# A change to a kernel

A Trainium2 kernel in raw Bass. Each change is traced through the code before it is run; then its result is given, and at the end why.

## The inputs

The reference program's inputs, by name, type and shape:

~~~text
x: float32 [4096, 128]
adj: float32 [4096, 4096]
L0_gnn_h0: float32 [4096, 128]
L0_gnn_a: float32 [256, 1]
L0_gnn_temp: float32 [5]
L0_ffn_gamma: float32 [128]
L0_ffn_beta: float32 [128]
L0_ffn_Wr: float32 [128, 8]
L0_ffn_br: float32 [8]
L0_ffn_W1: float32 [8, 128, 256]
L0_ffn_b1: float32 [8, 256]
L0_ffn_W2: float32 [8, 256, 128]
L0_ffn_b2: float32 [8, 128]
~~~

## The kernel

This version passes the check below. Parts that the changes do not touch are left out, as marked.

~~~python
from contextlib import ExitStack
import concourse.bass as bass
from concourse import mybir
P = 128
N = 4096
F = 128
T = N // P
SB = 4
W = SB * P
S = T // SB
CH = 4
JB = 2 * CH
B = T // JB
E = 8
H = 256
HH = H // P
EPS = 1e-5
THRESH = 1e-6
HEADROOM = 60.0
VS = 512.0
QS = 2.0 ** -60
F32 = mybir.dt.float32
BF16 = mybir.dt.bfloat16
F16 = mybir.dt.float16
U8 = mybir.dt.uint8
U32 = mybir.dt.uint32
ALU = mybir.AluOpType
ACT = mybir.ActivationFunctionType
X = mybir.AxisListType.X
def program(nc, x, adj, h0, a, temp, gamma, beta, Wr, br, W1, b1, W2, b2, out):
    with ExitStack() as ctx:
        def sb(name, shape, dt=F32):
            return ctx.enter_context(nc.sbuf_tensor(name, shape, dt))
        def sem(name):
            return ctx.enter_context(nc.semaphore(name))
        ds = bass.ds
        XG = 4
        NG = T // SB
        feat_dram = nc.dram_tensor("feat_dram", (N, F), F32, kind="Internal").ap()
        thr_dram = nc.dram_tensor("thr_dram", (T, P), F32, kind="Internal").ap()
        edges = sb("edges", [P, T * N], U8)
        stage = sb("stage", [P, 4096])
        nat = sb("nat", [P, 2048])
        thr = sb("thr", [P, 2, W])
        v = sb("v", [P, 2, T, 2 * F], F16)
        sq = sb("sq", [P, T, 2, 6], BF16)
        ring = sb("ring", [P, 2, 4, W], BF16)
        t1 = sb("t1", [P, SB, 2 * F])
        xs = sb("xs", [P, SB, F])
        colmean = sb("colmean", [P, F])
        identb = sb("identb", [P, P], BF16)
        ident = sb("ident", [P, P])
        mean = sb("mean", [P, T])
# ... lines 54 to 62 left out
        loc = sb("loc", [P, 16, SB])
        small = sb("small", [P, 6, 8])
        acol = sb("acol", [P, 2])
        xn = edges[:, 28 * N:32 * N].bitcast(F32).rearrange("p (t d) -> p t d", d=F)
        xnt = edges[:, 24 * N:28 * N].bitcast(F32)
        pro = edges[:, 20 * N:24 * N].bitcast(F32)
        pf = pro[:, 0:1024].rearrange("p (k t) -> p k t", t=T)
        gmax = pro[:, 1024:1026]
        nbias = pro[:, 1056:1088]
        thrT = pro[0:T, 1152:1280]
        stats = pro[:, 1280:1472].rearrange("p (t c) -> p t c", c=6)
        meanvar = pro[:, 1536:1600].rearrange("p (t c) -> p t c", c=2)
        adjc = stage[:].rearrange("p (c t w) -> p c t w", c=2, t=SB)
        natb = nat[:].bitcast(BF16).rearrange("p (c t w) -> p c t w", c=2, t=SB)
        feats = stage[:].rearrange("p (t d) -> p t d", d=F)
        w1s = stage[:, 0:2048].rearrange("p (e h) -> p e h", e=E)
        w2s = stage[:, 2048:4096].rearrange("p (e k d) -> p e k d", e=E, k=HH)
        hT = [nat[:, 0:1024].rearrange("p (k w) -> p k w", k=HH),
              sb("hT1", [P, HH, W])]
        x2 = sb("x2", [P, SB, F])
        ft = nat[:, 1024:1536].rearrange("p (t d) -> p t d", d=F)
        h0s = nat[:, 1536:2048].rearrange("p (t d) -> p t d", d=F)
        xnT = thr[:, 0, :]
        prod = thr[:, 1, :]
        wrs = sb("wrs", [P, E])
        b2s = sb("b2s", [E, F])
        bcol = sb("bcol", [P, E, HH])
        gb = sb("gb", [P, 2])
        brb = sb("brb", [P, E])
        iota = sb("iota", [P, E])
        lg = sb("lg", [P, SB, E])
        top = sb("top", [P, SB, 8])
        tix = sb("tix", [P, SB, 8], U32)
        wf = sb("wf", [P, 2, SB, E])
        wT = thr[0:E, 1, :]
        bank = [ctx.enter_context(nc.psum_tensor(f"bank{i}", [P, 512], F32)) for i in range(8)]
        acc, sqb = bank[0:4], bank[4]
        tp = [bank[5], bank[6]]
        hb = [bank[5], bank[6]]
        yb = [bank[4], bank[7]]
        x_in = [sem(f"x_in{g}") for g in range(XG)]
        a_in, w_in = sem("a_in"), sem("w_in")
        const_done = sem("const_done")
        adj_in = [sem("adj_in0"), sem("adj_in1")]
        ln_done, sq_done = sem("ln_done"), sem("sq_done")
        norm_done = [sem("norm_dve"), sem("norm_act")]
        turned, copied = sem("turned"), [sem("copied_dve"), sem("copied_act")]
        hi_done = sem("hi_done")
        pro_dve, pro_act, pro_pe = sem("pro_dve"), sem("pro_act"), sem("pro_pe")
        thr_out, thr_in, thr_free = sem("thr_out"), sem("thr_in"), sem("thr_free")
        v_done = sem("v_done")
        gt_done, gt2_done, tp_done, code_done = sem("gt_done"), sem("gt2_done"), sem("tp_done"), sem("code_done")
        pos_ready, neg_ready, ring_free = sem("pos_ready"), sem("neg_ready"), sem("ring_free")
        scale_ready, evac_done, acc_free = sem("scale_ready"), sem("evac_done"), sem("acc_free")
        xs_in, feat_ready, feat_out = sem("xs_in"), sem("feat_ready"), sem("feat_out")
        sums_ready, inverse_ready = sem("sums_ready"), sem("inverse_ready")
        combined, rows_done = sem("combined"), sem("rows_done")
        f_in = [sem(f"f_in{k}") for k in range(3)]
        v2_done, weights_in = sem("v2_done"), sem("weights_in")
        mean_done = sem("mean_done")
        x2_in, ln2_var, ln2_sqrt, xn2_ready = sem("x2_in"), sem("ln2_var"), sem("ln2_sqrt"), sem("xn2_ready")
        xT_done, xT_ready, lg_done, gap_ready, gap_exp = (
            sem("xT_done"), sem("xT_ready"), sem("lg_done"), sem("gap_ready"), sem("gap_exp"))
        wf_ready, wT_done, wT_ready, b2_done, b2_added = (
            sem("wf_ready"), sem("wT_done"), sem("wT_ready"), sem("b2_done"), sem("b2_added"))
        h_done, h_ready, y_done, y_added = sem("h_done"), sem("h_ready"), sem("y_done"), sem("y_added")
        out_ready, out_done, x_used, x2_free = sem("out_ready"), sem("out_done"), sem("x_used"), sem("x2_free")
        adj_v = adj.rearrange("(t p) (k w) -> p t k w", p=P, w=CH * P)
        x_v = x.rearrange("(t p) d -> p t d", p=P)
        h0_v = h0.rearrange("(t p) d -> p t d", p=P)
        out_v = out.rearrange("(t p) d -> p t d", p=P)
        feat_v = feat_dram.rearrange("(t p) d -> p t d", p=P)
        RING = 4
        PAIRS = T // 2
        BP = JB // 2
        FG = (0, JB, T - SB, T)
        FE = 4
        def row(ap, n):
            return ap.rearrange("(o n) -> o n", o=1).to_broadcast([P, n])
        block = ctx.enter_context(nc.Block())
        @block.sync
        def _(sp):
# ... lines 145 to 151 left out
            def chunk(s, b, c):
                sp.dma_start(adjc[:, c], adj_v[:, ds(s * SB, SB), b * 2 + c, :]).then_inc(adj_in[c], 16)
            def next_chunks(s, b):
                for c in range(2):
                    sp.wait_ge(gt_done, s * (2 * B) + (2 * b + c - 1))
                    sp.wait_ge(gt2_done, s * (2 * B) + (2 * b + c - 1))
                    chunk(s, b, c)
            def thresholds(s):
                sp.dma_start(thr[:, 0, :].rearrange("p (t d) -> p t d", d=P),
                             thr_dram[ds(s * SB, SB), :].unsqueeze(0).to_broadcast([P, SB, P])
                             ).then_inc(thr_in, 16)
            def rows(s):
                sp.wait_ge(feat_out, s * 16 + 16)
                sp.dma_start(xs[:], x_v[:, ds(s * SB, SB), :]).then_inc(xs_in, 16)
            def store_features(s):
                sp.wait_ge(feat_ready, s + 1)
                sp.dma_start(feat_v[:, ds(s * SB, SB), :], xs[:]).then_inc(feat_out, 16)
            def superblock(s, first=False, last=False):
                if not first:
                    next_chunks(s, 0)
                    rows(s - 1)
                next_chunks(s, 1)
                if not last:
                    sp.wait_ge(thr_free, s + 1)
                    thresholds(s + 1)
                next_chunks(s, 2)
                next_chunks(s, 3)
                if not first:
                    store_features(s - 1)
            chunk(0, 0, 0)
            chunk(0, 0, 1)
            sp.wait_ge(pro_act, 1)
            sp.dma_start(thr_dram, thrT).then_inc(thr_out, 16)
            sp.wait_ge(thr_out, 16)
            thresholds(0)
            sp.sem_inc(feat_out, 16)
            superblock(0, first=True)
            with sp.Fori(1, S - 1, 1) as s:
                superblock(s)
            superblock(S - 1, last=True)
            rows(S - 1)
            sp.wait_ge(gt_done, 2 * B * S)
            sp.wait_ge(gt2_done, 2 * B * S)
            for k in range(2):
                sp.dma_start(feats[:, FG[k]:FG[k + 1]], feat_v[:, FG[k]:FG[k + 1]]).then_inc(f_in[k], 16)
            store_features(S - 1)
            sp.wait_ge(feat_out, 16 * S + 16)
            sp.dma_start(feats[:, FG[2]:T], feat_v[:, FG[2]:T]).then_inc(f_in[2], 16)
            sp.wait_ge(v2_done, PAIRS)
            sp.wait_ge(mean_done, 1)
            sp.dma_start(w1s, W1.rearrange("e d h -> d e h")).then_inc(weights_in, 16)
            sp.dma_start(w2s, W2.rearrange("e (k h) d -> h e k d", h=P)).then_inc(weights_in, 16)
            sp.sem_inc(x2_free, 1)
            with sp.Fori(0, S, 1) as s:
                sp.wait_ge(out_ready, s + 1)
                sp.dma_start(out_v[:, ds(s * SB, SB), :], x2[:]).then_inc(out_done, 16)
                sp.wait_ge(out_done, s * 16 + 16)
                sp.sem_inc(x2_free, 1)
            sp.wait_ge(out_done, 16 * S)
        raw = loc[:, 2:6].rearrange("p k t -> p (k t)")
        factors = raw.rearrange("p (t g) -> p t g", g=4)
        @block.gpsimd
        def _(pool):
            nc.gpsimd.memset(identb[:], 0.0)
            nc.gpsimd.memset(ident[:], 0.0)
            nc.gpsimd.memset(meancol[:], 1.0 / N)
            nc.gpsimd.iota(iota[:], [[1, E]], base=0, channel_multiplier=0,
                           allow_small_or_imprecise_dtypes=True)
            pool.drain()
            nc.gpsimd.affine_select(out=identb[:], in_=identb[:], compare_op=ALU.not_equal, fill=1.0,
                                    base=0, pattern=[[-1, P]], channel_multiplier=1)
            nc.gpsimd.affine_select(out=ident[:], in_=ident[:], compare_op=ALU.not_equal, fill=1.0,
                                    base=0, pattern=[[-1, P]], channel_multiplier=1)
            pool.drain().then_inc(const_done, 1)
            pool.dma_start(wrs[:], Wr).then_inc(w_in, 16)
            pool.dma_start(b2s[:], b2).then_inc(w_in, 16)
            pool.dma_start(gb[:, 0:1], gamma.rearrange("(d o) -> d o", o=1)).then_inc(w_in, 16)
            pool.dma_start(gb[:, 1:2], beta.rearrange("(d o) -> d o", o=1)).then_inc(w_in, 16)
            pool.dma_start(brb[:], row(br, E)).then_inc(w_in, 16)
            with nc.allow_non_contiguous_dma(reason="8 KiB of biases, once"):
                pool.dma_start(bcol[:], b1.rearrange("e (k h) -> h e k", h=P)).then_inc(w_in, 16)
            pool.wait_ge(pro_dve, 1)
            nc.gpsimd.partition_all_reduce(gmax[:, 1:2], gmax[:, 0:1], P,
                                           bass.bass_isa.ReduceOp.max).then_inc(pro_dve, 1)
            def softmax_sums(s):
                sl = ds(s * SB, SB)
# ... lines 238 to 274 left out
            def features(s):
# ... lines 276 to 283 left out
                pool.drain()
                nc.gpsimd.tensor_tensor(xs[:], xs[:], mu, ALU.add)
                pool.drain()
                nc.gpsimd.tensor_scalar(t1[:, :, 0:F], xs[:], -THRESH, THRESH, ALU.max, ALU.min)
                pool.drain()
                nc.gpsimd.tensor_tensor(xs[:], xs[:], t1[:, :, 0:F], ALU.subtract).then_inc(feat_ready, 1)
                pool.drain().then_inc(rows_done, 1)
            def finish_rows(s):
                pool.wait_ge(combined, s + 1)
                softmax_sums(s)
                row_scales(s)
                features(s)
            pool.wait_ge(pro_dve, 4)
            with pool.Fori(0, S, 1) as s:
                finish_rows(s)
            def rows2(s):
                pool.dma_start(xs[:], x_v[:, ds(s * SB, SB), :]).then_inc(x2_in, 16)
                pool.dma_start(h0s, h0_v[:, ds(s * SB, SB), :]).then_inc(x2_in, 16)
                pool.dma_start(ft, feat_v[:, ds(s * SB, SB), :]).then_inc(x2_in, 16)
            pool.wait_ge(v2_done, PAIRS)
            rows2(0)
            with pool.Fori(1, S, 1) as s:
                pool.wait_ge(v2_done, PAIRS)
                pool.wait_ge(x_used, s)
                rows2(s)
        @block.scalar
        def _(act):
            act.wait_ge(ln_done, 1)
            nc.scalar.activation(rstd[:], meanvar[:, :, 1], ACT.Sqrt).then_inc(sq_done, 1)
            act.wait_ge(ln_done, 2)
            for g in range(1, NG, 2):
                for t in range(g * SB, (g + 1) * SB):
                    ins = nc.scalar.activation(xn[:, t], xn[:, t], ACT.Identity, scale=rstd[:, t:t + 1],
                                               bias=nbias[:, t:t + 1])
                ins.then_inc(norm_done[1], 1)
            for g in range(1, NG, 2):
                act.wait_ge(turned, g + 1)
                nc.scalar.activation(xnt[:, g * W:(g + 1) * W], bank[g % 7][:], ACT.Copy).then_inc(copied[1], 1)
            def edge_signs(c, landed):
                act.wait_ge(adj_in[c], landed)
                nc.scalar.activation(natb[:, c, 0:SB - 1], adjc[:, c, 0:SB - 1], ACT.Sign).then_inc(gt_done, 1)
            def positive_masks(s, jt, pair, p, coded=False):
                for q in range(2):
                    if not coded:
                        act.wait_ge(code_done, pair * 2 + (q + 1))
                    act.wait_ge(ring_free, pair * 2 + (q + 1))
                    nc.scalar.activation(ring[:, 0, (2 * p + q) % 4, :],
                                               edges[:, ds((jt + q) * N + s * W, W)], ACT.Relu,
                                               bias=kpow[:, 1, ds(jt + q, 1)], scale=kpow[:, 0, ds(jt + q, 1)]
                                         ).then_inc(pos_ready, 1)
            def evacuate(s, pairs, weights):
                if weights is row_weight:
                    act.wait_ge(rows_done, s + 1)
                act.wait_ge(ring_free, pairs * 2 + RING)
                for t in range(SB):
                    nc.scalar.activation(t1[:, t, :], acc[t][:, 0:2 * F], ACT.Copy,
                                         scale=weights(s, t)).then_inc(evac_done, 1)
            def row_weight(s, t):
                return wts[:, ds(s * SB + t, 1), 0]
            def row_scale(s, t):
                return cc[:, ds(s * SB + t, 1), 0]
            def high_parts(src, jt):
                for t, g in ((jt, 0), (jt, 1), (jt + 1, 0)):
                    ins = nc.scalar.activation(v[:, g, t, 0:F], src[:, t], ACT.Copy, scale=mant[:, g, t:t + 1])
                ins.then_inc(hi_done, 1)
            def step(s, b, prev=None, first=False, last=False):
                n = s * B + b
                edge_signs(1, n * 16 + 16)
                for p in range(BP):
                    if p == BP // 2 and not last:
                        edge_signs(0, n * 16 + 32)
                    if first:
                        high_parts(xn, b * JB + 2 * p)
                    positive_masks(s, b * JB + 2 * p, n * BP + p, p)
                    if prev is not None and p == 1:
                        evacuate(prev, s * PAIRS, row_weight)
            def superblock(s, first=False, last=False):
                step(s, 0, None if first else s - 1, first=first)
                for b in range(1, B):
                    step(s, b, first=first, last=last and b == B - 1)
            edge_signs(0, 16)
            act.wait_ge(pro_pe, 2)
            nc.scalar.activation(thrT, bank[3][0:T, 0:P], ACT.Copy).then_inc(pro_act, 1)
            act.wait_ge(a_in, 32)
            nc.scalar.activation(coe[:, 5:10], coe[:, 0:5], ACT.Exp, scale=-1.0).then_inc(pro_act, 1)
            act.wait_ge(pro_dve, 3)
            nc.scalar.activation(pf[:, 8:12], pf[:, 4:8], ACT.Exp).then_inc(pro_act, 1)
            act.wait_ge(pro_dve, 4)
            superblock(0, first=True)
            with act.Fori(1, S - 1, 1) as s:
                superblock(s)
            superblock(S - 1, last=True)
            evacuate(S - 1, S * PAIRS, row_weight)
            def gelu(s, e):
                for k in range(HH):
                    act.wait_ge(h_done, s * (E * HH) + (e * HH + k + 1))
                    if k == 0:
                        act.wait_ge(y_done, s * E + (e + 1))
                    nc.scalar.activation(hT[e % 2][:, k, :], hb[k][:], ACT.Gelu,
                                         bias=bcol[:, e, k:k + 1]).then_inc(h_ready, 1)
            def propagate(s, front, tail):
                for p in range(PAIRS):
                    if tail is not None and p < E - (FE - 1):
                        gelu(tail, FE - 1 + p)
                    if front is not None and p > PAIRS - FE:
                        gelu(front, p - (PAIRS - FE) - 1)
                    if front is None and tail is None:
                        if 2 * p in FG:
                            act.wait_ge(f_in[FG.index(2 * p)], 16)
                        high_parts(feats, 2 * p)
                    if s is not None:
                        positive_masks(s, 2 * p, (s + S) * PAIRS + p, p, coded=True)
                    if front is None:
                        continue
                    if p == 1:
                        evacuate(front, front * PAIRS + (S + 1) * PAIRS, row_scale)
                    if p == 5:
                        act.wait_ge(ln2_var, front + 1)
                        nc.scalar.activation(loc[:, 8, :], loc[:, 7, :], ACT.Sqrt).then_inc(ln2_sqrt, 1)
                    if p == 10:
                        act.wait_ge(gap_ready, front + 1)
                        nc.scalar.activation(small[:, 1, 0:SB], small[:, 0, 0:SB], ACT.Exp).then_inc(gap_exp, 1)
# ... lines 406 to 412 left out
        def _(dve):
            def bc(ap, n=T):
                return ap.unsqueeze(2).to_broadcast([P, n, F])
# ... lines 416 to 438 left out
            def edge_signs(c, landed):
                dve.wait_ge(adj_in[c], landed)
                nc.vector.tensor_scalar(natb[:, c, SB - 1], adjc[:, c, SB - 1], 0.0, None,
                                        ALU.is_gt).then_inc(gt2_done, 1)
# ... lines 443 to 447 left out
            nc.vector.tensor_scalar(pf[:, 3], pf[:, 1], -1.0, None, ALU.mult).then_inc(ln_done, 1)
            nc.vector.tensor_reduce(gmax[:, 0:1], pf[:, 2], X, ALU.max).then_inc(pro_dve, 1)
            nc.vector.tensor_copy(f2[:], pf[:, 2])
            dve.wait_ge(pro_act, 2)
# ... lines 452 to 502 left out
            dve.drain().then_inc(pro_dve, 1)
            def split(src, g, t0, n, scratch):
                nc.vector.tensor_tensor(scratch, src, bc(mant[:, g, t0:t0 + n], n), ALU.mult)
                dve.drain()
                nc.vector.tensor_copy(v[:, g, t0:t0 + n, 0:F], scratch)
                dve.drain()
                return nc.vector.tensor_tensor(v[:, g, t0:t0 + n, F:2 * F], scratch,
                                               v[:, g, t0:t0 + n, 0:F], ALU.subtract)
            def low_parts(src, jt, made):
                hi, lo = v[:, :, :, 0:F], v[:, :, :, F:2 * F]
                nc.vector.tensor_scalar(hi[:, 1, jt + 1], src[:, jt + 1], mant[:, 1, jt + 1:jt + 2], None, ALU.mult)
                dve.wait_ge(hi_done, made)
                for t, g in ((jt, 0), (jt, 1), (jt + 1, 0), (jt + 1, 1)):
                    if (t, g) == (jt + 1, 1):
                        dve.drain()
                    ins = nc.vector.scalar_tensor_tensor(lo[:, g, t], src[:, t], mant[:, g, t:t + 1],
                                                         hi[:, g, t], ALU.mult, ALU.subtract)
                return ins
            def codes(s, b, n, p):
                dve.wait_ge(tp_done, n * BP + (p + 1))
                for q in (2 * p, 2 * p + 1):
                    jt = b * JB + q
                    nc.vector.scalar_tensor_tensor(
                        edges[:, ds(jt * N + s * W, W)], thr[:, 1, :], f2[:, ds(jt, 1)],
                        tp[p % 2][:].bitcast(F16)[:, (q % 2) * W:(q % 2 + 1) * W], ALU.is_lt, ALU.add
                    ).then_inc(code_done, 1)
            def negative_masks(s, jt, pair, p, coded=False):
                for q in range(2):
                    dve.wait_ge(ring_free, pair * 2 + (q + 1))
                    if not coded:
                        dve.wait_ge(code_done, pair * 2 + (q + 1))
                    nc.vector.tensor_scalar(ring[:, 1, (2 * p + q) % 4, :],
                                                  edges[:, ds((jt + q) * N + s * W, W)], 2.0,
                                                  kpow[:, 2, ds(jt + q, 1)], ALU.is_equal, ALU.mult
                                            ).then_inc(neg_ready, 1)
            def combine(s, evacuated, weights):
                for t in range(SB):
                    dve.wait_ge(evac_done, evacuated + (t + 1))
                    nc.vector.scalar_tensor_tensor(t1[:, t, :], acc[t][:, 2 * F:4 * F], weights(s, t),
                                                   t1[:, t, :], ALU.mult, ALU.add).then_inc(acc_free, 1)
                return dve.drain()
            def read_squares(s):
                dve.wait_ge(rows_done, s)
                dve.wait_ge(ring_free, s * (2 * PAIRS) + RING)
                nc.vector.tensor_reduce(raw, sqb[:, 0:SB * 12].rearrange("p (g c) -> p g c", c=3), X, ALU.add)
                dve.drain()
            def invert_sums(s):
                dve.wait_ge(sums_ready, s + 1)
                nc.vector.reciprocal(loc[:, 8], loc[:, 7]).then_inc(inverse_ready, 1)
            def row_weight(s, t):
                return wts[:, ds(s * SB + t, 1), 2]
            def row_scale(s, t):
                return cc[:, ds(s * SB + t, 1), 1]
            def step(s, b, prev=None, first=False, last=False):
                n = s * B + b
                for p in range(BP):
                    if p == 0:
                        edge_signs(1, n * 16 + 16)
                    if p == BP // 2 and not last:
                        edge_signs(0, n * 16 + 32)
                    codes(s, b, n, p)
                    if first:
                        low_parts(xn, b * JB + 2 * p, b * BP + p + 1).then_inc(v_done, 1)
                    if p:
                        negative_masks(s, b * JB + 2 * (p - 1), n * BP + (p - 1), p - 1)
                    if prev is not None and p == 1:
                        read_squares(s)
                        combine(prev, prev * SB, row_weight).then_inc(combined, 1)
                    if prev is not None and p == 2:
                        invert_sums(prev)
                negative_masks(s, b * JB + 2 * (BP - 1), n * BP + (BP - 1), BP - 1)
            def superblock(s, first=False, last=False):
# ... lines 575 to 578 left out
                if first:
                    for b in range(1, B):
                        step(s, b, first=True)
                    return
                with dve.Fori(1, B - 1 if last else B, 1) as b:
                    step(s, b)
                if last:
                    step(s, B - 1, last=True)
            superblock(0, first=True)
            with dve.Fori(1, S - 1, 1) as s:
                superblock(s)
            superblock(S - 1, last=True)
            read_squares(S)
            combine(S - 1, (S - 1) * SB, row_weight).then_inc(combined, 1)
            dve.wait_ge(w_in, 96)
            def attended(s):
                sl = ds(s * SB, SB)
                nc.vector.tensor_copy(loc[:, 6], cc[:, sl, 2])
                nc.vector.tensor_scalar(loc[:, 2], rs[:, sl], coe[:, 1:2], coe[:, 10:11], ALU.mult, ALU.add)
                nc.vector.tensor_tensor(t1[:, :, 0:F], t1[:, :, 0:F], t1[:, :, F:2 * F], ALU.add)
                dve.drain()
                for t in range(SB):
                    nc.vector.scalar_tensor_tensor(t1[:, t, 0:F], colmean[:], loc[:, 6, t:t + 1],
                                                   t1[:, t, 0:F], ALU.mult, ALU.add)
                dve.drain()
                dve.wait_ge(x2_in, s * 48 + 48)
            def layer_rows(s):
                pu = t1[:, :, 0:F]
                nc.vector.scalar_tensor_tensor(ft, pu, coe[:, 8:9], ft, ALU.mult, ALU.add)
                nc.vector.scalar_tensor_tensor(xs[:], pu, coe[:, 1:2], xs[:], ALU.mult, ALU.add)
                dve.drain()
                nc.vector.scalar_tensor_tensor(xs[:], h0s, coe[:, 11:12], xs[:], ALU.mult, ALU.add)
                dve.drain()
                for t in range(SB):
                    nc.vector.scalar_tensor_tensor(xs[:, t, :], ft[:, t, :], loc[:, 2, t:t + 1], xs[:, t, :],
                                                   ALU.mult, ALU.add)
                dve.drain()
            def norm_stats():
                for t in range(SB):
                    nc.vector.bn_stats(small[:, 2 + t, 0:6], xs[:, t, :])
                dve.drain()
                for t in range(SB):
                    nc.vector.bn_aggr(loc[:, 9:11, t], small[:, 2 + t, 0:6])
                dve.drain()
                nc.vector.tensor_scalar(loc[:, 11], loc[:, 10], EPS, EPS, ALU.add, ALU.mult)
                dve.drain()
                nc.vector.tensor_tensor(loc[:, 7], loc[:, 11], loc[:, 10], ALU.add).then_inc(ln2_var, 1)
            def norm_rows(s):
                dve.wait_ge(ln2_sqrt, s + 1)
                nc.vector.reciprocal(loc[:, 12], loc[:, 8])
                dve.drain()
                for t in range(SB):
                    ins = nc.vector.tensor_scalar(t1[:, t, 0:F], xs[:, t, :], loc[:, 9, t:t + 1],
                                                  loc[:, 12, t:t + 1], ALU.subtract, ALU.mult)
                ins.then_inc(xn2_ready, 1)
            def norm_columns(s):
                dve.wait_ge(xT_done, s + 1)
                nc.vector.tensor_scalar(xnT, hb[0][:], gb[:, 0:1], gb[:, 1:2], ALU.mult, ALU.add).then_inc(xT_ready, 1)
            def two_largest(s):
                dve.wait_ge(lg_done, s + 1)
                nc.vector.tensor_tensor(lg[:], hb[1][:, 0:SB * E].rearrange("p (t e) -> p t e", e=E),
                                        brb[:].unsqueeze(1).to_broadcast([P, SB, E]), ALU.add)
                dve.drain()
                for t in range(SB):
                    nc.vector.max(top[:, t, :], lg[:, t, :])
                dve.drain()
                for t in range(SB):
                    nc.vector.max_index(tix[:, t, :], top[:, t, :], lg[:, t, :])
                nc.vector.tensor_tensor(small[:, 0, 0:SB], top[:, :, 1], top[:, :, 0], ALU.subtract).then_inc(gap_ready, 1)
                dve.drain()
                nc.vector.tensor_copy(top[:, :, 2:4], tix[:, :, 0:2])
            def expert_weights(s):
# ... lines 651 to 657 left out
                for t in range(SB):
                    for k in range(2):
                        nc.vector.tensor_scalar(wf[:, k, t, :], iota[:], top[:, t, 2 + k:3 + k],
                                                loc[:, 14 + k, t:t + 1], ALU.is_equal, ALU.mult)
                dve.drain()
                nc.vector.tensor_tensor(wf[:, 0], wf[:, 0], wf[:, 1], ALU.add).then_inc(wf_ready, 1)
            def expert_biases(s):
                dve.wait_ge(wT_done, s + 1)
                nc.vector.tensor_copy(wT, yb[1][0:E, :]).then_inc(wT_ready, 1)
                dve.wait_ge(b2_done, s + 1)
                dve.wait_ge(x2_free, s + 1)
                nc.vector.tensor_tensor(x2[:], xs[:], yb[0][:].rearrange("p (t d) -> p t d", d=F), ALU.add).then_inc(b2_added, 1)
                dve.drain().then_inc(x_used, 1)
            def add_expert(s, e):
                dve.wait_ge(y_done, s * E + (e + 3))
                if e == 0:
                    dve.wait_ge(b2_added, s + 1)
                else:
                    dve.wait_ge(y_added, s * E + (e + 1))
                for t in range(SB):
                    ins = nc.vector.scalar_tensor_tensor(
                        x2[:, t, :], yb[(e + 1) % 2][:, t * F:(t + 1) * F], wf[:, 0, t, e:e + 1],
                        x2[:, t, :], ALU.mult, ALU.add)
                ins.then_inc(y_added, 1)
            def propagate(s, front, tail):
                for p in range(PAIRS):
                    if front is None and tail is None:
                        if 2 * p in FG:
                            dve.wait_ge(f_in[FG.index(2 * p)], 16)
                        low_parts(feats, 2 * p, PAIRS + p + 1).then_inc(v2_done, 1)
                        if p == 2:
                            invert_sums(S - 1)
                    if s is not None:
                        negative_masks(s, 2 * p, (s + S) * PAIRS + p, p, coded=True)
                    if tail is not None and p < E - (FE - 2):
                        add_expert(tail, FE - 2 + p)
                        if FE - 2 + p == E - 1:
                            dve.drain().then_inc(out_ready, 1)
                    if front is None:
                        continue
                    if p == 1:
                        combine(front, (front + S) * SB, row_scale)
                    if p == 2:
                        attended(front)
                    if p == 3:
                        layer_rows(front)
                    if p == 4:
                        norm_stats()
                    if p == 5:
                        norm_rows(front)
                    if p == 7:
                        norm_columns(front)
                    if p == 9:
                        two_largest(front)
                    if p == 10:
                        expert_weights(front)
                    if p == 12:
                        expert_biases(front)
                    if p > PAIRS - FE + 1:
                        add_expert(front, p - (PAIRS - FE + 2))
            propagate(0, None, None)
            dve.wait_ge(mean_done, 1)
            nc.vector.tensor_copy(colmean[:], bank[7][:, 0:F])
            dve.drain()
            dve.wait_ge(w_in, 96)
            propagate(1, 0, None)
            with dve.Fori(2, S, 1) as s:
                propagate(s, s - 1, s - 2)
            propagate(None, S - 1, S - 2)
            propagate(None, None, S - 1)
        @block.tensor
        def _(pe):
            pe.sem_inc(ring_free, RING)
            pe.sem_inc(acc_free, SB)
            pe.sem_inc(rows_done, 1)
            pe.wait_ge(const_done, 1)
            for g in range(NG):
                pe.wait_ge(norm_done[g % 2], g // 2 + 1)
                if g >= 7:
                    pe.wait_ge(copied[(g - 7) % 2], (g - 7) // 2 + 1)
                for t in range(SB):
                    tr = nc.tensor.transpose(bank[g % 7][:, t * P:(t + 1) * P], xn[:, g * SB + t], ident[:])
                tr.then_inc(turned, 1)
            pe.wait_ge(a_in, 32)
            for t in range(T):
                g = t // SB
                if t % SB == 0:
                    pe.wait_ge(copied[g % 2], g // 2 + 1)
                mm = nc.tensor.matmul(bank[7][:, 2 * t:2 * t + 2], xnt[:, t * P:(t + 1) * P], acol[:],
                                      start=True, stop=True)
            mm.then_inc(pro_pe, 1)
            def turn(p, chunks):
                pe.wait_ge(gt_done, chunks)
                pe.wait_ge(gt2_done, chunks)
                for q in range(2):
                    for t in range(SB):
                        k = (2 * p + q) % CH
                        tr = nc.tensor.transpose(
                            tp[p % 2][:].bitcast(BF16)[:, q * W + t * P:q * W + (t + 1) * P],
                            natb[:, (p * 2) // CH % 2, t, k * P:(k + 1) * P], identb[:])
                tr.then_inc(tp_done, 1)
            def sums(s, jt, pair, p, first, squares, before=0):
                for q in range(2):
# ... lines 761 to 763 left out
                    for t in range(SB):
                        if lead:
                            pe.wait_ge(acc_free, s * SB + (before * SB + t + 1))
                        for g in range(2):
# ... lines 768 to 770 left out
                            if squares:
                                o = (t * 2 + g) * 6
                                mm = nc.tensor.matmul(sqb[:, o:o + 6], lhs, sq[:, ds(jt + q, 1), g, :],
                                                      start=lead and g == 0 and t == 0, stop=False,
                                                      skip_group_check=True)
                    mm.then_inc(ring_free, 1)
            def step(s, b, first=False, last=False):
                n = s * B + b
                for p in range(BP):
                    if p < BP - 2 or not last:
                        pe.wait_ge(code_done, (n * BP + p) * 2 + 2)
                        turn((p + 2) % BP, n * 2 + ((p + 2) // 2 + 1))
                    pe.wait_ge(v_done, b * BP + p + 1)
                    sums(s, b * JB + 2 * p, n * BP + p, p, first and p == 0, True)
            def superblock(s, last=False):
                step(s, 0, first=True)
                with pe.Fori(1, B - 1 if last else B, 1) as b:
                    step(s, b)
                if last:
                    step(s, B - 1, last=True)
            turn(0, 1)
            turn(1, 1)
            pe.wait_ge(ln_done, 3)
            nc.tensor.transpose(bank[3][0:T, 0:P], pf[:, 3], ident[:]).then_inc(pro_pe, 1)
            for t in range(T):
                mm = nc.tensor.matmul(bank[4][:, 0:F], meancol[:].to_broadcast([P, P]), xn[:, t], start=(t == 0), stop=(t == T - 1))
            mm.then_inc(pro_pe, 1)
            with pe.Fori(0, S - 1, 1) as s:
                superblock(s)
            superblock(S - 1, last=True)
            pe.sem_inc(y_done, 2)
            pe.sem_inc(y_added, 1)
            def rows_to_columns(s):
                pe.wait_ge(xn2_ready, s + 1)
                for t in range(SB):
                    tr = nc.tensor.transpose(hb[0][:, t * P:(t + 1) * P], t1[:, t, 0:F], ident[:])
                tr.then_inc(xT_done, 1)
            def logits(s):
                pe.wait_ge(xT_ready, s + 1)
                for t in range(SB):
                    mm = nc.tensor.matmul(hb[1][:, t * E:(t + 1) * E], xnT[:, t * P:(t + 1) * P], wrs[:],
                                          start=True, stop=True)
                mm.then_inc(lg_done, 1)
            def weights_to_columns(s):
                pe.wait_ge(wf_ready, s + 1)
                pe.wait_ge(y_added, s * E + 1)
                for t in range(SB):
                    tr = nc.tensor.transpose(yb[1][0:E, t * P:(t + 1) * P], wf[:, 0, t, :], ident[:])
                tr.then_inc(wT_done, 1)
            def expert_biases(s):
                pe.wait_ge(wT_ready, s + 1)
                for t in range(SB):
                    mm = nc.tensor.matmul(yb[0][:, t * F:(t + 1) * F], wT[:, t * P:(t + 1) * P], b2s[:],
                                          start=True, stop=True)
                mm.then_inc(b2_done, 1)
            def hidden(s, e):
                for k in range(HH):
                    if e == 0 and k:
                        pe.wait_ge(gap_ready, s + 1)
                    if e:
                        pe.wait_ge(h_ready, s * (E * HH) + (e * HH + k - 1))
                    nc.tensor.matmul(hb[k][:], w1s[:, e, k * P:(k + 1) * P], xnT,
                                     start=True, stop=True).then_inc(h_done, 1)
            def expert_rows(s, e):
                pe.wait_ge(h_ready, s * (E * HH) + (e * HH + 2))
                pe.wait_ge(y_added, s * E + max(e, 1))
                if e == 1:
                    pe.wait_ge(b2_added, s + 1)
                for t in range(SB):
                    for k in range(HH):
                        mm = nc.tensor.matmul(yb[(e + 1) % 2][:, t * F:(t + 1) * F],
                                              hT[e % 2][:, k, t * P:(t + 1) * P], w2s[:, e, k, :],
                                              start=(k == 0), stop=(k == HH - 1))
                mm.then_inc(y_done, 1)
            def propagate(s, front, tail):
                for p in range(PAIRS):
                    if s is not None:
                        if front is None:
                            pe.wait_ge(v2_done, p + 1)
                        sums(s, 2 * p, (s + S) * PAIRS + p, p, p == 0, False, S)
                        if front is None:
                            for t in (2 * p, 2 * p + 1):
                                mm = nc.tensor.matmul(bank[7][:, 0:F], meancol[:].to_broadcast([P, P]), feats[:, t],
                                                      start=(t == 0), stop=(t == T - 1))
                            if p == PAIRS - 1:
                                mm.then_inc(mean_done, 1)
                    if tail is not None and p < E - FE:
                        if FE + p + 1 < E:
                            hidden(tail, FE + p + 1)
                        expert_rows(tail, FE + p)
                    if front is None:
                        continue
                    if p == 5:
                        rows_to_columns(front)
                    if p == 7:
                        logits(front)
                    if p == 9:
                        hidden(front, 0)
                    if p == 10:
                        weights_to_columns(front)
                    if p == 11:
                        expert_biases(front)
                    if p >= PAIRS - FE:
                        hidden(front, p - (PAIRS - FE) + 1)
                        expert_rows(front, p - (PAIRS - FE))
            pe.wait_ge(w_in, 96)
            propagate(0, None, None)
            pe.wait_ge(weights_in, 32)
            propagate(1, 0, None)
            with pe.Fori(2, S, 1) as s:
                propagate(s, s - 1, s - 2)
            propagate(None, S - 1, S - 2)
            propagate(None, None, S - 1)
_INS = ["x", "adj", "L0_gnn_h0", "L0_gnn_a", "L0_gnn_temp", "L0_ffn_gamma", "L0_ffn_beta", "L0_ffn_Wr",
        "L0_ffn_br", "L0_ffn_W1", "L0_ffn_b1", "L0_ffn_W2", "L0_ffn_b2"]
def kernel(**inputs):
    import numpy as _np
    import concourse.bacc as _bacc
    from concourse import mybir as _mybir
    from concourse.bass_utils import run_bass_kernel_spmd as _run
    nc = _bacc.Bacc("TRN2", target_bir_lowering=False, num_devices=1, dynamic_dma_scratch_size=8192)
    arrays, args = {}, []
    for name in _INS:
        arr = _np.ascontiguousarray(inputs[name])
        arrays[f"in_{name}"] = arr
        args.append(nc.dram_tensor(f"in_{name}", arr.shape, _mybir.dt.from_np(arr.dtype), kind="ExternalInput").ap())
    args.append(nc.dram_tensor("out_x", (N, F), F32, kind="ExternalOutput").ap())
# ... lines 898 to 901 left out
~~~

## The check

Each version is built for the chip and then run in the instruction-level simulator with its race detector on. The run must end, and the outputs must be finite and agree with the reference within bounds. A version can fail by a data race, a semaphore race, a deadlock, NaN or inf, wrong values, a read of memory that it has not written, or a refusal by the build. The simulator fills memory that was never written with NaN and refuses most reads of bytes that still belong to an earlier tile.

## Change 1, to the kernel above

~~~diff
--- before.py
+++ after.py
@@ -75,10 +75,13 @@
         adjc = stage[:].rearrange("p (c t w) -> p c t w", c=2, t=SB)
         natb = nat[:].bitcast(BF16).rearrange("p (c t w) -> p c t w", c=2, t=SB)
         feats = stage[:].rearrange("p (t d) -> p t d", d=F)
-        w1s = stage[:, 0:2048].rearrange("p (e h) -> p e h", e=E)
+        w1 = stage[:, 0:2048].bitcast(F16).rearrange("p (k e h) -> p k e h", k=2, e=E)
         w2s = stage[:, 2048:4096].rearrange("p (e k d) -> p e k d", e=E, k=HH)
         hT = [nat[:, 0:1024].rearrange("p (k w) -> p k w", k=HH),
               sb("hT1", [P, HH, W])]
+        w1s = [part.rearrange("p k (e h) -> p (k e) h", h=H) for part in hT]
+        z = sb("z", [P, 2, W], F16)
+        bound = sb("bound", [P, 8])
         x2 = sb("x2", [P, SB, F])
         ft = nat[:, 1024:1536].rearrange("p (t d) -> p t d", d=F)
         h0s = nat[:, 1536:2048].rearrange("p (t d) -> p t d", d=F)
@@ -93,7 +96,7 @@
         lg = sb("lg", [P, SB, E])
         top = sb("top", [P, SB, 8])
         tix = sb("tix", [P, SB, 8], U32)
-        wf = sb("wf", [P, 2, SB, E])
+        wf = identb[:].bitcast(F32).rearrange("p (k t e) -> p k t e", k=2, t=SB)
         wT = thr[0:E, 1, :]
         bank = [ctx.enter_context(nc.psum_tensor(f"bank{i}", [P, 512], F32)) for i in range(8)]
         acc, sqb = bank[0:4], bank[4]
@@ -119,6 +122,7 @@
         combined, rows_done = sem("combined"), sem("rows_done")
         f_in = [sem(f"f_in{k}") for k in range(3)]
         v2_done, weights_in = sem("v2_done"), sem("weights_in")
+        w1_in, bounds_done, w1_split, z_ready = sem("w1_in"), sem("bounds_done"), sem("w1_split"), sem("z_ready")
         mean_done = sem("mean_done")
         x2_in, ln2_var, ln2_sqrt, xn2_ready = sem("x2_in"), sem("ln2_var"), sem("ln2_sqrt"), sem("xn2_ready")
         xT_done, xT_ready, lg_done, gap_ready, gap_exp = (
@@ -192,6 +196,9 @@
             rows(S - 1)
             sp.wait_ge(gt_done, 2 * B * S)
             sp.wait_ge(gt2_done, 2 * B * S)
+            sp.wait_ge(code_done, 2 * S * PAIRS)
+            for k in range(2):
+                sp.dma_start(w1s[k], W1[k * (E // 2):(k + 1) * (E // 2)].rearrange("e d h -> d e h")).then_inc(w1_in, 16)
             for k in range(2):
                 sp.dma_start(feats[:, FG[k]:FG[k + 1]], feat_v[:, FG[k]:FG[k + 1]]).then_inc(f_in[k], 16)
             store_features(S - 1)
@@ -199,7 +206,6 @@
             sp.dma_start(feats[:, FG[2]:T], feat_v[:, FG[2]:T]).then_inc(f_in[2], 16)
             sp.wait_ge(v2_done, PAIRS)
             sp.wait_ge(mean_done, 1)
-            sp.dma_start(w1s, W1.rearrange("e d h -> d e h")).then_inc(weights_in, 16)
             sp.dma_start(w2s, W2.rearrange("e (k h) d -> h e k d", h=P)).then_inc(weights_in, 16)
             sp.sem_inc(x2_free, 1)
             with sp.Fori(0, S, 1) as s:
@@ -296,6 +302,9 @@
             pool.wait_ge(pro_dve, 4)
             with pool.Fori(0, S, 1) as s:
                 finish_rows(s)
+            pool.wait_ge(bounds_done, 1)
+            nc.gpsimd.partition_all_reduce(bound[:, 2:4], bound[:, 0:2], P,
+                                           bass.bass_isa.ReduceOp.max).then_inc(bounds_done, 1)
             def rows2(s):
                 pool.dma_start(xs[:], x_v[:, ds(s * SB, SB), :]).then_inc(x2_in, 16)
                 pool.dma_start(h0s, h0_v[:, ds(s * SB, SB), :]).then_inc(x2_in, 16)
@@ -380,7 +389,8 @@
                     if k == 0:
                         act.wait_ge(y_done, s * E + (e + 1))
                     nc.scalar.activation(hT[e % 2][:, k, :], hb[k][:], ACT.Gelu,
-                                         bias=bcol[:, e, k:k + 1]).then_inc(h_ready, 1)
+                                         bias=bcol[:, e, k:k + 1],
+                                         scale=bound[:, 6:7]).then_inc(h_ready, 1)
             def propagate(s, front, tail):
                 for p in range(PAIRS):
                     if tail is not None and p < E - (FE - 1):
@@ -591,6 +601,48 @@
             read_squares(S)
             combine(S - 1, (S - 1) * SB, row_weight).then_inc(combined, 1)
             dve.wait_ge(w_in, 96)
+            def bounds():
+                dve.wait_ge(w1_in, 32)
+                dve.wait_ge(w_in, 96)
+                for k in range(2):
+                    part = w1s[k].rearrange("p e h -> p (e h)")
+                    nc.vector.tensor_reduce(loc[:, 0, k:k + 1], part, X, ALU.max)
+                    nc.vector.tensor_reduce(loc[:, 1, k:k + 1], part, X, ALU.min)
+                dve.drain()
+                nc.vector.tensor_scalar(loc[:, 1, 0:2], loc[:, 1, 0:2], -1.0, None, ALU.mult)
+                nc.vector.tensor_scalar(loc[:, 0, 2:4], gb[:], -1.0, None, ALU.mult)
+                dve.drain()
+                nc.vector.tensor_tensor(loc[:, 0, 0:2], loc[:, 0, 0:2], loc[:, 1, 0:2], ALU.max)
+                nc.vector.tensor_tensor(loc[:, 0, 2:4], loc[:, 0, 2:4], gb[:], ALU.max)
+                dve.drain()
+                nc.vector.tensor_tensor(bound[:, 0:1], loc[:, 0, 0:1], loc[:, 0, 1:2], ALU.max)
+                nc.vector.scalar_tensor_tensor(bound[:, 1:2], loc[:, 0, 2:3], 12.0, loc[:, 0, 3:4],
+                                               ALU.mult, ALU.add).then_inc(bounds_done, 1)
+            def scales():
+                dve.wait_ge(bounds_done, 2)
+                nc.vector.tensor_scalar(bound[:, 2:4], bound[:, 2:4], 1e-18, None, ALU.max)
+                dve.drain()
+                nc.vector.tensor_scalar(bound[:, 4:6].bitcast(U32), bound[:, 2:4].bitcast(U32), 0x7F800000, None,
+                                        ALU.bitwise_and)
+                dve.drain()
+                nc.vector.tensor_scalar(bound[:, 4:6], bound[:, 4:6], 2.0 ** -13, None, ALU.mult)
+                dve.drain()
+                nc.vector.reciprocal(bound[:, 2:4], bound[:, 4:6])
+                nc.vector.tensor_tensor(bound[:, 6:7], bound[:, 4:5], bound[:, 5:6], ALU.mult)
+                dve.drain()
+            def split_weights(q):
+                src = w1s[q // 2][:, q % 2 * 2:q % 2 * 2 + 2]
+                hi, lo = w1[:, 0, 2 * q:2 * q + 2], w1[:, 1, 2 * q:2 * q + 2]
+                nc.vector.tensor_scalar(hi, src, bound[:, 2:3], None, ALU.mult)
+                dve.drain()
+                nc.vector.scalar_tensor_tensor(lo, src, bound[:, 2:3], hi, ALU.mult,
+                                               ALU.subtract).then_inc(w1_split, 1)
+            def split_columns():
+                dve.drain()
+                nc.vector.tensor_scalar(z[:, 0], xnT, bound[:, 3:4], None, ALU.mult)
+                dve.drain()
+                nc.vector.scalar_tensor_tensor(z[:, 1], xnT, bound[:, 3:4], z[:, 0], ALU.mult,
+                                               ALU.subtract).then_inc(z_ready, 1)
             def attended(s):
                 sl = ds(s * SB, SB)
                 nc.vector.tensor_copy(loc[:, 6], cc[:, sl, 2])
@@ -687,6 +739,8 @@
                         low_parts(feats, 2 * p, PAIRS + p + 1).then_inc(v2_done, 1)
                         if p == 2:
                             invert_sums(S - 1)
+                        if p == 8:
+                            bounds()
                     if s is not None:
                         negative_masks(s, 2 * p, (s + S) * PAIRS + p, p, coded=True)
                     if tail is not None and p < E - (FE - 2):
@@ -705,8 +759,12 @@
                         norm_stats()
                     if p == 5:
                         norm_rows(front)
+                    if tail is None and s is not None and p >= 2 and p < 6:
+                        split_weights(p - 2)
                     if p == 7:
                         norm_columns(front)
+                    if p == 8:
+                        split_columns()
                     if p == 9:
                         two_largest(front)
                     if p == 10:
@@ -718,8 +776,7 @@
             propagate(0, None, None)
             dve.wait_ge(mean_done, 1)
             nc.vector.tensor_copy(colmean[:], bank[7][:, 0:F])
-            dve.drain()
-            dve.wait_ge(w_in, 96)
+            scales()
             propagate(1, 0, None)
             with dve.Fori(2, S, 1) as s:
                 propagate(s, s - 1, s - 2)
@@ -825,12 +882,17 @@
                 mm.then_inc(b2_done, 1)
             def hidden(s, e):
                 for k in range(HH):
+                    if e == 0 and k == 0:
+                        pe.wait_ge(w1_split, 4)
+                        pe.wait_ge(z_ready, s + 1)
                     if e == 0 and k:
                         pe.wait_ge(gap_ready, s + 1)
                     if e:
                         pe.wait_ge(h_ready, s * (E * HH) + (e * HH + k - 1))
-                    nc.tensor.matmul(hb[k][:], w1s[:, e, k * P:(k + 1) * P], xnT,
-                                     start=True, stop=True).then_inc(h_done, 1)
+                    for i, j in ((0, 0), (0, 1), (1, 0)):
+                        mm = nc.tensor.matmul(hb[k][:], w1[:, i, e, k * P:(k + 1) * P], z[:, j],
+                                              start=(i + j == 0), stop=(i == 1))
+                    mm.then_inc(h_done, 1)
             def expert_rows(s, e):
                 pe.wait_ge(h_ready, s * (E * HH) + (e * HH + 2))
                 pe.wait_ge(y_added, s * E + max(e, 1))
@@ -875,7 +937,7 @@
                         expert_rows(front, p - (PAIRS - FE))
             pe.wait_ge(w_in, 96)
             propagate(0, None, None)
-            pe.wait_ge(weights_in, 32)
+            pe.wait_ge(weights_in, 16)
             propagate(1, 0, None)
             with pe.Fori(2, S, 1) as s:
                 propagate(s, s - 1, s - 2)
~~~

### Trace

1. The diff, in order.
- Views: `w1` is stage[:, 0:2048] as F16 [P,2,8,256]; `w1s` becomes two FP32 views over `hT`; `z` [P,2,512] F16 and `bound` [P,8] are new.
- `wf` moves onto the bytes of `identb`.
- New semaphores: `w1_in`, `bounds_done`, `w1_split`, `z_ready`.
- SP: two W1 loads go before the `f_in` loads, after a new `code_done` wait; the old W1 load goes.
- Pool: a maximum of `bound[:, 0:2]` across partitions, after the row loop.
- ACT: gelu gets `scale=bound[:, 6:7]`.
- DVE: `bounds`, `scales`, `split_weights` and `split_columns` are added at p = 8, between the first two `propagate` calls, at p = 2..5 and at p = 8. A drain and a `w_in` wait are removed.
- PE: `hidden` issues three F16 matmuls and has two new waits; `weights_in` is awaited at 16.

2. Shapes. `w1`: 2048 floats are 4096 F16, and 2*8*256 = 4096. `w1s`: each part is [P,2,512], split into e=2, h=256. k has stride 512 and e has stride 256 with count 2, so (k e) merges to 4 experts of 256. W1[0:4] and W1[4:8] as d,e,h are [128,4,256], which match. `wf`: identb has 256 bytes per partition, 64 floats, and 2*4*8 = 64. `hT[1]` is the tensor object itself, not a `[:]` slice, when `.rearrange` is called on it; the language description writes `tensor.rearrange`, so nothing printed refuses it, but a small doubt stays.

3. Space. Printed tensors before the change: edges 131072, stage 16384, nat 8192, thr 4096, v 32768, sq 768, ring 4096, t1 4096, xs 2048, colmean 512, identb 256, ident 512, mean 128, loc 256, small 192, acol 8, hT1 4096, x2 2048, wrs 32, b2s 512, bcol 64, gb 8, brb 32, iota 32, lg, top and tix 384, wf 256. Sum 212848. Growth is 2048 + 32 - 256 = 1824, giving 214672. The Trainium skill's SBUF page gives 224 KiB active less the DMA scratch; the kernel asks for 8192 of scratch, leaving 221184. The remainder of 6512 must hold the tensors declared in the left-out lines 54 to 62. The names used from there (rstd, meancol, f2, kpow, mant, wts, cc, rs, coe) are per-tile tables, about 2 KiB at their visible indexing. The exact total cannot be formed, but it appears to fit.

4. Do the early W1 loads overwrite live data? w1s[0] is nat[:, 0:1024], which is natb with c = 0. Its writers are finished by `gt_done` and `gt2_done` at 2*B*S. Its readers are PE transposes. `codes` waits `tp_done` and then raises `code_done` twice per pair: B*BP = 16 pairs per superblock, so 2*S*PAIRS is the final value. `sp.wait_ge(code_done, 2 * S * PAIRS)` closes the reads. hT1 has no earlier user. `ft` and `h0s` lie at 1024 and above.

5. `w1_in`: two loads give 32, and `bounds` waits for 32, the full total, so no mixture of partial increments can satisfy it. `weights_in` now has one load, 16, and PE waits 16. PE learns of W1 through `w1_split`.

6. `bounds` writes loc rows 0 and 1 at p = 8 of `propagate(0, None, None)`. Is Pool possibly still in `finish_rows(S - 1)`? DVE has passed f_in[0] and f_in[1], which cover tiles 0..27; f_in[2], which depends on the last feature store, is awaited only at p = 14. `invert_sums(S - 1)` at p = 2 orders Pool only up to `sums_ready`. Thus Pool's later work is not ordered before `bounds`. Printed Pool names take rows 2..5 (`raw`, `factors`), and DVE exchanges rows 7 and 8 with it. Whether softmax_sums or row_scales touches rows 0 or 1 is in left-out lines 238 to 274 and is not guessed. No printed line shows a conflict; this stays the largest open risk.

7. Bound arithmetic. Row 0 gets two maxima, row 1 two minima, drained and negated; gb is negated into row 0, columns 2..3; a drain; then maxima. bound 0 is max|W1| and bound 1 is 12|gamma|+|beta|. A row of 128 normalised values cannot exceed sqrt(127) < 12, so bound 1 holds. The increment is on the last of two in-order DVE instructions. Pool waits 1, reduces over partitions, and raises to 2; DVE waits 2. There is no circular wait: DVE at p = 8 does not need Pool's later DMAs, and SP's `store_features` needs only `feat_ready`, raised before Pool blocks.

8. `scales`: the mask 0x7F800000 leaves the power of two. The skill's page on DVE operands says an immediate in raw-bit mode is a raw 32-bit pattern, and both views are U32. The value is also exact in FP32. Multiplication by 2^-13 makes the scaled magnitude less than 16384, which fits F16. Reciprocal is of a power of two. Writing bound 2:4 follows a drain after the last reader. Both reciprocal and product read 4:6 only, and a drain ends the helper. That also covers the removed drain after `colmean`. The removed `w_in` wait survives earlier in the DVE stream and in `bounds`.

9. `split_weights` runs only in `propagate(1, 0, None)`, p = 2,3,4,5 giving q = 0..3. q=0 takes experts 0,1 from part 0; q=1 takes 2,3; q=3 takes indices 2,3 of part 1, hence 6,7. It overwrites the first half of stage, part of feats: PE readers ended by `mean_done`, ACT readers by `hi_done` in `low_parts`, and DVE readers are earlier with drains between. w2s goes to the other half. Could gelu overwrite raw weights too early? Gelu for expert 0 first runs at p = 13 after `h_done`, whose matmul waited `w1_split` 4, raised after the last source read.

10. `z`: norm_columns writes xnT at p = 7, and `split_columns` drains at p = 8 before reading it, then drains between high and low. For front 0, z_ready becomes 1 and hidden waits 1; for a middle front f it waits f+1; for S-1 it waits S. Can z overwrite operands of the previous rows? PE issues hidden(tail,5..7) at p = 0..2, then the transposes at p = 5 that raise `xT_done`. The skill's TensorE page says matmuls complete in program order, so `xT_done` awaited at p = 7 orders z's rewrite. PE at p = 9 waits for DVE p = 8; DVE's p = 8 mask needs only ring slots freed through PE p = 6. No cycle.

11. `hidden`: (0,0) has start true, (0,1) continues, (1,0) has stop true. All are F16, K = 128, 512 columns, one bank. No other matmul enters that bank between them. Products reach at most 128*2^28, safe in FP32. The omitted low-by-low term is about 2^-22 relative. Activation computes func(scale*in + bias), so bound 6 cancels both scales and leaves the bias untouched. ACT sees bound 6 through DVE, `w1_split`, PE and `h_done`.

12. `wf` over identb: after Pool's set-up of it, identb's printed readers are the `turn` transposes. DVE consumed the last `tp_done` in `codes` before any propagation, so its first `wf` write is ordered. Both halves of wf are written before the sum. The later `wf` transposes use `ident`, which is intact.

13. No printed line yields a certain failure. The riskiest new access is the loc row 0/1 write against the unseen Pool tail, which the printed rows 2..5, 7 and 8 do not meet. The riskiest printed reuse is the W1 load over natb, closed by `sp.wait_ge(code_done, 2 * S * PAIRS)`. If the forecast is wrong, a data race on loc is the likeliest alternative, with a build refusal next. The forecast is a pass.

Verdict before the run: it passes the check (chance of passing: 66 in 100).

### Result

The version passed the check.

## Why change 1 passed

A near version failed with a data race:

~~~text
RaceCondition: Single-core race (core 0)
READ(thr) without proper synchronization with prior op WRITE(thr) which is DVE instruction #1028, but this READ is only synchronized with DVE instructions through #1025.
Prior Instruction I-3299 : DVE TensorScalarPtr wait:S[xT_done]>=1 out=[dt.float32@thr_set:[[1024, 128], [1, 512]]] in=[dt.float32@bank5_set:[[512, 128], [1, 512]], dt.float32@gb_set:[[2, 128], [1, 1]], dt.float32@gb_set+1:[[2, 128], [1, 1]]] op0=AluOpType.mult reverse0=False op1=AluOpType.add reverse1=False apply_transpose=False is_tensor_scalar_addr=False is_scalar_tensor_tensor=False is_tensor_tensor_scan=False negate_second_output=False  update:S[xT_ready]++1
[cut]
~~~

From that version to this one:

~~~diff
--- before.py
+++ after.py
@@ -639,4 +639,5 @@
                                                ALU.subtract).then_inc(w1_split, 1)
             def split_columns():
+                dve.drain()
                 nc.vector.tensor_scalar(z[:, 0], xnT, bound[:, 3:4], None, ALU.mult)
                 dve.drain()
~~~

At p = 7 `norm_columns` writes `xnT`, which is `thr[:, 0, :]`. At p = 8 `split_columns` reads it on the same engine. The wait before that write is on PE's `xT_done`, and the `xT_ready` increment is awaited by PE, so neither orders DVE's own read. The opening `dve.drain()` of `split_columns` does.

The near version differs only by that line. Its message names the `norm_columns` instruction: it waits for `S[xT_done]>=1`, reads bank5 and `gb`, and writes 512 columns of `thr`. It is DVE #1028, while the reader is ordered only through #1025. The cut text does not name the reader; it is likely the first `tensor_scalar` into `z[:, 0]`.

The rule comes from the message: DVE issue order alone does not order a read after a write. The Trainium skill's VectorE page agrees that a same-engine read-after-write is unsafe. It also measures that one intervening DVE op removes the stale read, and two `negative_masks` instructions stand between the reported pair. In `propagate(None, S - 1, S - 2)`, where `s` is None, no DVE instruction stands between write and read. Harm to the near version on a chip is therefore possible there, but was not run.

The early W1 load over `natb` holds through the `gt_done`, `gt2_done` and `code_done` waits. The rewrite of `z` holds through `xT_done`, since PE's matmuls complete in program order.

The trace in hindsight. The forecast was right. Step 10 decided it: "`split_columns` drains at p = 8 before reading it". Step 13 nevertheless ranked `loc` and `natb` as the riskiest accesses.

Step 3 is false. "ring 4096" should be 2*4*512*2 = 8192 bytes, so "Sum 212848" should be 216944, "giving 214672" should be 218768, and "The remainder of 6512" should be 2416. The rest of step 3 guessed the size of left-out tensors.

Step 6 left `loc` rows 0 and 1 open against left-out Pool lines. The pass settles that for the checker, along with the space total and the `.rearrange` on the `hT1` tensor in step 2.

To carry over. When a new DVE instruction reads what an earlier DVE instruction wrote, look between the two on that engine for a drain, or for a semaphore wait that proves the write complete. A wait before the write, or an increment that only PE awaits, does not by itself give this order.
